# A change to a kernel

A Trainium2 kernel in raw Bass. Each change is traced through the code before it is run; then its result is given, and at the end why.

## The kernel

This version passes the check below. Parts that the changes do not touch are left out, as marked.

~~~python
import concourse.bass as bass
from concourse import mybir
from contextlib import ExitStack
from functools import partial
F32 = mybir.dt.float32
BF16 = mybir.dt.bfloat16
U8 = mybir.dt.uint8
U32 = mybir.dt.uint32
I32 = mybir.dt.int32
ALU = mybir.AluOpType
ACT = mybir.ActivationFunctionType
AX = mybir.AxisListType
P = 128
S = 2048
D = 256
DT = D // P
NT = S // P
# ... lines 18 to 20 left out
SH = 16
NSH = D // SH
GH = 4
NG = NSH // GH
QC = 512
NQ = S // QC
QT = QC // P
DFF = 1024
FT = DFF // P
E = 8
R = 16
EXPERT_TILES = 2 * NT + E - 1
NEG = -1.0e30
EPS = 1e-5
Q_PARTS = (0, 0, 1, 0, 2, 1)
K_PARTS = (0, 1, 0, 2, 0, 1)
# ... lines 37 to 46 stand in the diff
        self.pairs = [len(self.key_tiles(c)) for c in range(NQ)]
        self.pairs_group = sum(self.pairs)
        self.jobs = [self.heads * QT * len(self.max_chunks(QT * c)) for c in range(NQ)]
# ... lines 50 to 63 stand in the diff
    nc.clear_and_free_semaphores(held)
    held.clear()
    nc.all_engine_barrier()
def constants(sb):
    c = {"semaphores": []}
    c["ident"] = sb("ident", [P, P], F32)
    c["ident_bf"] = sb("ident_bf", [P, P], BF16)
    c["eps"] = sb("eps", [P, 1], F32)
# ... lines 72 to 79 stand in the diff
        user = ctx.enter_context(nc.sbuf_tensor("user_mask", [1, CTX], U8))
        rows = ctx.enter_context(nc.sbuf_tensor("mask_rows", [1, 3, S], BF16))
        ones = ctx.enter_context(nc.sbuf_tensor("ones_bf", [P, P], BF16))
        done, s_x, s_user, s_rows, s_store, s_ones, s_ones_set, s_zeros = (
            ctx.enter_context(nc.semaphore(n)) for n in ("const_done", "load_x", "load_mask", "mask_rows",
                                                         "store_masks", "ones", "ones_set", "zeros"))
        block = ctx.enter_context(nc.Block())
        @block.sync
        def _(sp):
            sp.dma_start(user[:, :], t["mask"]).then_inc(s_user, 16)
            sp.dma_start(x_fm[:, :, :], t["x_fm"].rearrange("(t p) n -> p t n", p=P)).then_inc(s_x, 16)
            sp.wait_ge(s_ones, 1)
            sp.dma_start(q_st[ROW_MASK:ROW_MASK + 1, :, :, :], ones[:, :]).then_inc(s_ones_set, 16)
            sp.dma_start(k_st[ROW_MAX:ROW_MAX + 1, :, :, :], ones[:, :]).then_inc(s_ones_set, 16)
            sp.dma_start(x_tok[:, :, :], t["x"].rearrange("(t p) n -> p t n", p=P)).then_inc(s_x, 16)
            sp.wait_ge(s_rows, 5)
            sp.dma_start(masks.rearrange("(o r) n -> o r n", o=1), rows[:, :, :]).then_inc(s_store, 16)
# ... lines 97 to 100 left out
        def _(dve):
            dve.memset(ones[:, :], 1.0).then_inc(s_ones, 1)
            dve.memset(c["zeros"][:, :], 0.0).then_inc(s_zeros, 1)
            dve.memset(rows[:, 0, :], 0.0).then_inc(s_rows, 1)
            dve.memset(rows[:, 1, 0:CTX], 0.0).then_inc(s_rows, 1)
            dve.memset(rows[:, 1, CTX:S], NEG).then_inc(s_rows, 1)
            dve.memset(rows[:, 2, CTX:S], NEG).then_inc(s_rows, 1)
            dve.wait_ge(s_user, 16)
            dve.tensor_scalar(rows[:, 2, 0:CTX], user[:, :], 1.0, -NEG, ALU.subtract,
                              ALU.mult).then_inc(s_rows, 1)
        @block.gpsimd
        def _(pool):
            n = 0
            def fill(dst, value):
                nonlocal n
                pool.memset(dst, value).then_inc(done, 1)
                n += 1
                pool.wait_ge(done, n)
            def select(dst, op, fill_value, base, pattern, mult):
                nonlocal n
                pool.affine_select(out=dst, in_=dst, compare_op=op, fill=fill_value, base=base, pattern=pattern,
                                   channel_multiplier=mult).then_inc(done, 1)
                n += 1
                pool.wait_ge(done, n)
            fill(v_grp[:, :, :, :], 1.0)
            for eye in (c["ident"], c["ident_bf"]):
                fill(eye[:, :], 0.0)
                select(eye[:, :], ALU.not_equal, 1.0, 0, [[-1, P]], 1)
            fill(c["eps"][:, :], EPS)
            off = QC - P
            fill(c["causal_k"][:, :], 0.0)
            select(c["causal_k"][:, :], ALU.is_ge, NEG, -off, [[1, 2 * QC]], -1)
# ... lines 133 to 145 stand in the diff
        self.stat = sb("rn_stat", [P, NT, 6], F32)
        self.mean_var = sb("rn_mean_var", [P, NT, 2], F32)
        self.std = sb("rn_std", [P, NT], F32)
        self.inv = sb("rn_inv", [P, NT], F32)
        self.ps = [pb(f"rn_ps{i}", [P, QC], F32) for i in range(2)] if x_fm is not None else None
        self.s_stat, self.s_mv, self.s_std, self.s_inv, self.s_x, self.s_turn, self.s_fm = map(
            sem, ("rn_stat", "rn_mv", "rn_std", "rn_inv", "rn_x", "rn_turn", "rn_fm"))
        self.per_tile = 3 if gain is not None else 1
    def statistics(self, dve, t):
# ... lines 155 to 157 left out
    def root(self, act, quad):
        q = slice(quad * 4, quad * 4 + 4)
# ... lines 160 to 162 left out
    def scale(self, dve, quad):
        q = slice(quad * 4, quad * 4 + 4)
# ... lines 165 to 167 left out
        for t in range(quad * 4, quad * 4 + 4):
# ... lines 169 to 171 left out
            if self.gain is not None:
# ... lines 173 to 189 left out
def load_stacks(sp, at, g, slot, q_st, k_st, parts_q, parts_k, s_load):
    for n, (qp, kp) in enumerate(zip(Q_PARTS, K_PARTS)):
        rows = slice(n * SH, (n + 1) * SH)
        for st, parts, part, length in ((q_st, parts_q, qp, S), (k_st, parts_k, kp, at.keys)):
            src = parts[part, bass.ds(g * GH * SH, GH * SH), 0:length]
            sp.dma_start(st[rows, bass.ds(slot, 1), :, 0:length],
                         src.rearrange("(o j d) n -> d o j n", d=SH, o=1)).then_inc(s_load, 16)
LOADS = 2 * len(Q_PARTS)
def project(nc, at, name, x_fm, kv_fm, kv_source, w, bias, v_bias, v_tok, parts_q, parts_k, stacks, maxima, s_load,
            mask, cst):
    q_st, k_st = stacks
    units = [(side, m, k, min(QC, n - k)) for m in range(DT) for side, n in ((0, S), (1, at.keys))
             for k in range(0, n, QC)]
    first = len(units) // DT
    NB, NS = 4, 6
    ahead = MaxStream.windows(at)[0]
    PER_UNIT = 4
    def entries_after(u):
        if u < first:
            return range(0)
        done = (u - first) * PER_UNIT
        return range(min(done, len(ahead.entries)), min(done + PER_UNIT, len(ahead.entries)))
    with ExitStack() as ctx:
        def sb(n, shape, dt):
            return ctx.enter_context(nc.sbuf_tensor(f"{name}_{n}", shape, dt))
# ... lines 215 to 217 left out
        w_sb = sb("w", [P, 3, DT, D], F32)
# ... lines 219 to 224 left out
        ps_m = [ctx.enter_context(nc.psum_tensor(f"{name}_psm{i}", [P, QC], F32)) for i in range(2)]
        ps_v = ps_m + [ctx.enter_context(nc.psum_tensor(f"{name}_psv{i}", [P, QC], F32)) for i in range(2)]
        s_product, s_read = sem("product"), sem("read")
# ... lines 228 to 232 left out
        block = ctx.enter_context(nc.Block())
        @block.sync
        def _(sp):
            sp.dma_start(w_sb[:, 0, :, :], w[0].rearrange("(t p) n -> p t n", p=P)).then_inc(s_w, 16)
            sp.dma_start(bias_sb[:, :, :], bias.rearrange("s p t -> p s t")).then_inc(s_w, 16)
            sp.dma_start(w_sb[:, 1, :, :], w[1].rearrange("(t p) n -> p t n", p=P)).then_inc(s_wk, 16)
            if kv_source is not None:
                sp.dma_start(kv_fm[:, :, 0:CTX], kv_source.rearrange("(t p) n -> p t n", p=P)).then_inc(s_kv, 16)
            sp.dma_start(w_sb[:, 2, :, :], w[2].rearrange("(t p) n -> p t n", p=P)).then_inc(s_wv, 16)
            sp.dma_start(vb_sb[:, :], v_bias.to_broadcast((P, D))).then_inc(s_wv, 16)
            for slot in range(2):
                for j in range(GH):
                    sp.dma_start(k_st[ROW_MASK:ROW_MASK + 1, slot, j, 0:at.keys],
                                 mask[:, 0:at.keys]).then_inc(s_mask, 16)
            for u, (side, m, k, n) in enumerate(units):
                sp.wait_ge(s_low, u + 1)
                sp.wait_ge(s_mid, u + 1)
                sp.wait_ge(s_high, u + 1)
                dst = (parts_q, parts_k)[side]
                sp.dma_start(dst[:, m * P:(m + 1) * P, k:k + n].rearrange("s p n -> p s n"),
                             parts[:, u % NS, :, 0:n]).then_inc(s_store[u % NS], 16)
                if u == first - 1:
                    for i in range(NS):
                        sp.wait_ge(s_store[i], 16 * len(range(i, u + 1, NS)))
                    load_stacks(sp, at, 0, 0, q_st, k_st, parts_q, parts_k, s_load)
            for (_, c), x in ahead.turn_at.items():
                maxima.send(sp, 0, c, s_read, x + 1)
            for i in range(NS):
                sp.wait_ge(s_store[i], 16 * len(range(i, len(units), NS)))
            sp.wait_ge(s_mask, 16 * 2 * GH)
        @block.tensor
        def _(pe):
            def entries(some):
                for x in some:
                    if x == 0:
                        pe.wait_ge(s_load, 16 * LOADS)
                        pe.wait_ge(s_mask, 16 * 2 * GH)
                        pe.wait_ge(s_vout, at.tiles)
                    if x >= 2:
                        pe.wait_ge(s_read, x - 1)
                    maxima.product(pe, 0, ahead.entries[x], ps_m[x % 2], s_product)
            def v_tiles():
                for i in range(at.tiles):
# ... lines 276 to 282 stand in the diff
            for u, (side, m, k, n) in enumerate(units):
                if u == S // QC:
                    pe.wait_ge(s_wk, 16)
                    if kv_source is not None:
                        pe.wait_ge(s_kv, 16)
                        pe.wait_ge(s_pad, 1)
                if u == first:
                    pe.wait_ge(s_wv, 32)
                    v_tiles()
                src = (x_fm, kv_fm)[side]
                if u >= NB:
                    pe.wait_ge(s_high, u - NB + 1)
                for t in range(DT):
                    mm = pe.matmul(ps[u % NB][:, 0:n], w_sb[:, side, t, m * P:(m + 1) * P], src[:, t, k:k + n],
                                   start=(t == 0), stop=(t == DT - 1))
                mm.then_inc(s_mm, 1)
                entries(entries_after(u))
            entries(range(entries_after(len(units) - 1).stop, len(ahead.entries)))
        @block.scalar
        def _(act):
            act.wait_ge(s_w, 32)
            for u, (side, m, k, n) in enumerate(units):
# ... lines 305 to 314 left out
        def _(pool):
            if kv_source is not None:
                pool.memset(kv_fm[:, :, CTX:CTXP], 0.0).then_inc(s_pad, 1)
                pool.wait_ge(s_pad, 1)
            for u, (side, m, k, n) in enumerate(units):
# ... lines 320 to 324 left out
        def _(dve):
            def low(u):
                n = units[u][3]
# ... lines 328 to 332 left out
            def entries(some):
                for x in some:
                    dve.wait_ge(s_product, x + 1)
                    maxima.reduce(dve, 0, ahead.entries[x], ps_m[x % 2], s_read, x + 1)
            def v_tiles():
                for i in range(at.tiles):
                    dve.wait_ge(s_vmm, i + 1)
                    dve.tensor_tensor(v_tok[:, i, :], ps_v[i % 4][:, 0:D], vb_sb[:, :],
                                      ALU.add).then_inc(s_vout, 1)
            for u, (side, m, k, n) in enumerate(units):
                if u == first:
# ... lines 344 to 346 left out
                entries(entries_after(u))
                dve.wait_ge(s_exact, u + 1)
                dve.wait_ge(s_high, u + 1)
                if u >= 2:
                    dve.wait_ge(s_low, u - 1)
                dve.tensor_tensor(rest[:, u % 2, 0:n], exact[:, u % 2, 0:n], parts[:, u % NS, 0, 0:n],
                                  ALU.subtract).then_inc(s_rest, 1)
                if u >= 1 and u != first:
                    low(u - 1)
# ... lines 356 to 362 stand in the diff
        for dg in range(groups):
            for c in range(NQ):
                jobs = [(h, a, i, k, n) for h in range(at.heads) for a in range(QT)
                        for i, (k, n) in enumerate(at.max_chunks(QT * c + a))]
                for job in jobs:
                    out.append(("max", dg, c) + job + (job is jobs[-1],))
                    waiting = [(w, due - 1) for w, due in waiting]
                    if waiting and waiting[0][1] <= 0:
                        out.append(waiting.pop(0)[0])
# ... lines 372 to 374 left out
    def windows(cls, at):
        one, two = cls.sequence(at, 1), cls.sequence(at, 2)
        ahead = cls.AHEAD[at.kind]
        return cls(one[:ahead]), cls(two[ahead:ahead + len(one)]), cls(one[ahead:])
    def __init__(self, entries):
        self.entries = entries
        self.turn_at = {e[1:3]: x for x, e in enumerate(entries) if e[0] == "turn"}
    def spread(self, at):
        starts = {(0, c): sum(at.pairs[:c]) for c in range(NQ)}
        starts[(1, 0)] = at.pairs_group
        due = [(max(starts[step] - 1.5, 1), x + 1) for step, x in self.turn_at.items() if step in starts]
        due.append((at.pairs_group, len(self.entries)))
        knots = [(0, 0)]
        while knots[-1][0] < at.pairs_group:
            k0, n0 = knots[-1]
            left = [(k, n) for k, n in due if k > k0]
            knots.append(max(left, key=lambda d: ((d[1] - n0) / (d[0] - k0), d[0])))
# ... lines 392 to 395 left out
        self.places, done = [], 0
        for k in range(at.pairs_group):
# ... lines 398 to 402 left out
            self.places.append(row)
class Maxima:
    def __init__(self, nc, at, name, sb, stacks, cst):
        self.at, self.cst = at, cst
        self.q_st, self.k_st = stacks
        self.columns = at.heads * QT
        self.part = sb(f"{name}_part_max", [P, self.columns, 4], F32)
# ... lines 410 to 414 left out
    def product(self, pe, g, entry, bank, s_product):
        at, q_st, k_st, cst = self.at, self.q_st, self.k_st, self.cst
        dg, c = entry[1:3]
        if entry[0] == "turn":
            pe.wait_ge(self.s_found, (g + dg) * NQ + c + 1)
            pe.transpose(bank[:, :].bitcast(BF16)[0:self.columns, 0:P], self.neg[:, :],
                         cst["ident_bf"][:, :]).then_inc(s_product, 1)
            return
        h, a, i, k, w, last = entry[3:]
        t, slot = QT * c + a, (g + dg) % 2
        out = bank[:, 0:w]
        masked = at.kind == "band" or (at.kind == "causal" and k + w == (t + 1) * P)
        for half in range(at.halves):
            rows = ROW_MASK + 1 if half == 0 else ROWS_SPLIT
            j = at.halves * h + half
            mm = pe.matmul(out, q_st[0:rows, slot, j, t * P:(t + 1) * P], k_st[0:rows, slot, j, k:k + w],
# ... lines 431 to 437 stand in the diff
        mm.then_inc(s_product, 1)
    def reduce(self, dve, g, entry, bank, s_read, count):
        dg, c = entry[1:3]
        n = (g + dg) * NQ + c
        if entry[0] == "turn":
            if not (type(n) is int and n == 0):
                dve.wait_ge(self.s_sent, 16 * self.at.heads * n)
            dve.tensor_copy(self.row[:, :], bank[:, :].bitcast(BF16)[0:self.columns, 0:P]).then_inc(s_read, 1)
            return
        h, a, i, k, w, last = entry[3:]
        dve.tensor_reduce(self.part[:, h * QT + a, i:i + 1], bank[:, 0:w], AX.X, ALU.max).then_inc(s_read, 1)
        if last:
            dve.wait_ge(s_read, count)
            dve.tensor_reduce(self.neg[:, :], self.part[:, :, 0:len(self.at.max_chunks(QT * c))], AX.X, ALU.max,
                              negate=True).then_inc(self.s_found, 1)
            dve.wait_ge(self.s_found, n + 1)
    def send(self, sp, slot, c, s_read, count):
        sp.wait_ge(s_read, count)
        for h in range(self.at.heads):
            sp.dma_start(self.q_st[ROW_MAX:ROW_MAX + 1, bass.ds(slot, 1), self.at.halves * h,
                                   c * QC:(c + 1) * QC],
                         self.row[h * QT:(h + 1) * QT, :]).then_inc(self.s_sent, 16)
def attend(nc, at, name, v_tok, parts_q, parts_k, o_tok, stacks, maxima, s_load, closing, cst, behind):
    scale = float(at.head_dim) ** -0.5
    HEADS, UNITS, HALVES = at.heads, at.units, at.halves
    q_st, k_st, v_grp = stacks
# ... lines 464 to 469 stand in the diff
        def sb(n, shape, dt):
            return ctx.enter_context(nc.sbuf_tensor(f"{name}_{n}", shape, dt))
        def pb(n, shape, dt):
            return ctx.enter_context(nc.psum_tensor(f"{name}_{n}", shape, dt))
        def sem(n):
            cst["semaphores"].append(nc.alloc_semaphore(f"{name}_{n}"))
            return cst["semaphores"][-1]
        inv_den = sb("inv_den", [P, QT, GH, 1], F32)
        o_raw = sb("o_raw", [P, QC], F32)
        prob = sb("prob", [P, 2, HEADS, QC], F32)
        ps_s = [pb(f"ps_s{i}", [P, 2, QC], F32) for i in range(2)]
        ps_m = [pb(f"ps_m{i}", [P, QC], F32) for i in range(2)]
        ps_o = pb("ps_o", [P, QC], F32)
        ps_x = pb("ps_x", [P, QC], F32)
        s_scores = sem("scores")
        s_prob = sem("prob")
# ... lines 486 to 493 left out
        block = ctx.enter_context(nc.Block())
# ... lines 495 to 498 left out
        def slot(g):
            return g % 2
        @block.sync
        def _(sp):
            def group(g, stream, last):
                if not last:
                    sp.wait_ge(s_load, 16 * LOADS * (g + 1))
                    sp.wait_ge(s_pv, 2 + pairs_before(g, 0))
                    load_stacks(sp, at, g + 1, slot(g + 1), q_st, k_st, parts_q, parts_k, s_load)
                for (dg, c), x in stream.turn_at.items():
                    maxima.send(sp, slot(g + dg), c, s_mred, 2 + entries_before(g) + x + 1)
# ... lines 510 to 515 left out
        def _(pool):
# ... lines 517 to 522 left out
            def group(g):
                pool.wait_ge(s_pv, 2 + pairs_before(g, 0))
                for some in (slice(0, V_FIRST), slice(V_FIRST, at.tiles)):
                    pool.tensor_copy(v_grp[:, some, :, 0:SH],
                                     v_tok[:, some, bass.ds(g * GH * SH, GH * SH)]
                                     .rearrange("p t (j d) -> p t j d", d=SH)).then_inc(s_vgrp, 1)
            with pool.Fori(0, NG - 1) as g:
                group(g)
            group(NG - 1)
        @block.tensor
        def _(pe):
            def scores(g, c, k, kt, u, un, between):
                bank = ps_s[k % 2 if UNITS == 1 else u]
                pe.wait_ge(s_prob, un + 1)
# ... lines 537 to 557 stand in the diff
                                       k_st[0:ROW_MAX + 1, bass.ds(slot(g), 1), h, kt * P:(kt + 1) * P],
                                       q_st[0:ROW_MAX + 1, bass.ds(slot(g), 1), h, c * QC:(c + 1) * QC],
                                       start=True, stop=not diag)
                        if diag:
                            off = QC - P - P * (kt - QT * c)
                            mm = pe.matmul(bank[:, hh, :], cst["ident_bf"][:, :],
                                           cst["causal_k"][:, off:off + QC], start=False, stop=True)
                    if hh == 0:
                        between()
                mm.then_inc(s_scores, 1)
            def times_v(g, c, i, k, kt, between):
                if i == 0:
                    pe.wait_ge(s_ocopy, g * NQ + c + 1)
                    if c == 0:
                        pe.wait_ge(s_vgrp, 2 * g + 1)
                if c == (1 if at.kind == "band" else 0) and i == (0 if at.kind == "band" else V_FIRST):
                    pe.wait_ge(s_vgrp, 2 * g + 2)
# ... lines 575 to 590 stand in the diff
                        for j in range(GH):
                            mm = pe.matmul(ps_o[32 * j:32 * j + 32, qs], v_grp[:, kt, j, :],
                                           prob[:, k % 2, j, qs], start=(i == 0 and half == 0),
                                           stop=(i == n - 1), skip_group_check=True)
                        if half == 0:
                            between()
                mm.then_inc(s_pv, 1)
            def turn_out(n):
                pe.wait_ge(s_ocopy, n + 2)
# ... lines 600 to 603 left out
                mm.then_inc(s_turn, 1)
            def group(g, stream, before):
                k = 0
                for c in range(NQ):
                    n = g * NQ + c
                    pe.wait_ge(maxima.s_sent, 16 * HEADS * (n + 1))
                    for i, kt in enumerate(at.key_tiles(c)):
                        places = [partial(entries, g, stream, place) for place in stream.places[k]]
                        for u in range(UNITS):
# ... lines 613 to 624 stand in the diff
                return before
            def entries(g, stream, place):
                for x in place:
                    stream_entry(g, stream, x)
            def stream_entry(g, stream, x):
                ahead = [i for i, e in enumerate(stream.entries) if e[1] == 1]
                if ahead and x == ahead[0]:
                    pe.wait_ge(s_load, 16 * LOADS * (g + 2))
                pe.wait_ge(s_mred, entries_before(g) + x + 1)
                maxima.product(pe, g, stream.entries[x], ps_m[x % 2], s_msc)
            before = None
            for g in range(NG):
                before = group(g, body if g < NG - 1 else end, before)
            times_v(*before, lambda: None)
            turn_out(NG * NQ - 1)
        @block.scalar
        def _(act):
            def copy_o(g, c):
# ... lines 643 to 645 left out
                act.activation(o_raw[:, :], ps_o[:, :], ACT.Copy).then_inc(s_ocopy, 1)
            def group(g, first=False):
                k = 0
                for c in range(NQ):
                    for i in range(at.pairs[c]):
                        pair = pairs_before(g, 0) + k
                        act.wait_ge(s_pv, pair + (2 if k == 0 and at.pairs_group % 2 else 1))
                        for u in range(UNITS):
                            un = UNITS * pair + u
                            act.wait_ge(s_scores, un + 1)
                            bank = ps_s[k % 2 if UNITS == 1 else u]
                            act.activation(prob[:, k % 2, 2 * u:2 * u + 2, :], bank[:, :, :], ACT.Exp,
                                           scale=scale).then_inc(s_prob, 1)
                        if i == 0 and not (first and c == 0):
# ... lines 660 to 664 left out
            group(0, first=True)
# ... lines 666 to 669 left out
        def _(dve):
            def normalise(g, c):
                gg, cc = (g - 1, NQ - 1) if c < 0 else (g, c)
                n = g * NQ + c
                heads = ps_x[:, :].rearrange("p (a j d) -> p a j d", a=QT, j=GH)
                dve.wait_ge(s_turn, n + 2)
                dve.reciprocal(inv_den[:, :, :, :], heads[:, :, :, SH:SH + 1]).then_inc(s_inv, 1)
                dve.wait_ge(s_inv, n + 1)
                dve.tensor_tensor(o_tok[:, cc * QT:(cc + 1) * QT, bass.ds(gg * GH * SH, GH * SH)]
                                  .rearrange("p a (j d) -> p a j d", d=SH), heads[:, :, :, 0:SH],
                                  inv_den[:, :, :, :].to_broadcast((P, QT, GH, SH)), ALU.mult).then_inc(s_norm, 1)
            def group(g, stream, first=False):
                k = 0
                for c in range(NQ):
                    for i in range(at.pairs[c]):
                        for place in stream.places[k]:
                            for x in place:
# ... lines 687 to 693 stand in the diff
            dve.wait_ge(s_norm, 1)
            group(0, body, first=True)
            with dve.Fori(1, NG - 1) as g:
                group(g, body)
            group(NG - 1, end)
            normalise(NG, -1)
def load_closing(sp, wo_sb, bo_sb, gain, s_w, wo, bo, gamma, beta):
    sp.dma_start(wo_sb[:, :, :], wo.rearrange("(t p) n -> p t n", p=P)).then_inc(s_w, 16)
    sp.dma_start(bo_sb[:, :], bo.to_broadcast((P, D))).then_inc(s_w, 16)
    if gamma is not None:
        sp.dma_start(gain[:, 0, :], gamma.to_broadcast((P, D))).then_inc(s_w, 16)
        sp.dma_start(gain[:, 1, :], beta.to_broadcast((P, D))).then_inc(s_w, 16)
def close_attention(nc, name, x_tok, dst, x_fm, o_tok, closing, keep, cst):
    with ExitStack() as ctx:
        def sb(n, shape, dt):
            return ctx.enter_context(nc.sbuf_tensor(f"{name}_{n}", shape, dt))
        def pb(n, shape, dt):
            return ctx.enter_context(nc.psum_tensor(f"{name}_{n}", shape, dt))
# ... lines 712 to 716 left out
        ps_o = [pb(f"pso{i}", [P, QC], F32) for i in range(2)]
# ... lines 718 to 721 left out
        block = ctx.enter_context(nc.Block())
        loads = 16 * (2 if gain is None else 4)
# ... lines 724 to 734 left out
        def _(pe):
            def turn(t):
                if t >= 2:
                    pe.wait_ge(s_fm, t - 1)
                for m in range(DT):
                    mm = pe.transpose(ps_o[t % 2][:, m * P:(m + 1) * P], o_tok[:, t, m * P:(m + 1) * P],
# ... lines 741 to 761 left out
        def _(act):
            def copy(t):
# ... lines 764 to 766 left out
                act.activation(o_fm[:, t % 2, :, :], ps_o[t % 2][:, 0:D].rearrange("p (a b) -> p a b", a=DT),
# ... lines 768 to 790 left out
def gelu_ffn(nc, name, x_tok, z_tok, x_fm, w1, b1, w2, b2, cst):
    with ExitStack() as ctx:
        def sb(n, shape, dt):
            return ctx.enter_context(nc.sbuf_tensor(f"{name}_{n}", shape, dt))
        def pb(n, shape, dt):
            return ctx.enter_context(nc.psum_tensor(f"{name}_{n}", shape, dt))
# ... lines 797 to 808 left out
        block = ctx.enter_context(nc.Block())
# ... lines 810 to 884 left out
def route(nc, name, x_fm, gate_w, gate_b, cols, gates, top, sums, spread, cst, load_more=lambda sp: None):
    lora = cols > E
    with ExitStack() as ctx:
        def sb(n, shape, dt):
            return ctx.enter_context(nc.sbuf_tensor(f"{name}_{n}", shape, dt))
# ... lines 890 to 892 left out
        w_sb = sb("w", [P, DT, cols], F32)
# ... lines 894 to 907 left out
        block = ctx.enter_context(nc.Block())
        @block.sync
        def _(sp):
            sp.dma_start(w_sb[:, :, :], gate_w.rearrange("(t p) n -> p t n", p=P)).then_inc(s_w, 16)
# ... lines 912 to 914 left out
        def _(pe):
            pe.wait_ge(s_w, 32)
            for t in range(NT):
                if t >= 2:
                    pe.wait_ge(s_logit, t - 1)
                for k in range(DT):
                    mm = pe.matmul(ps[t % 2][:, 0:cols], x_fm[:, k, t * P:(t + 1) * P], w_sb[:, k, :],
# ... lines 922 to 987 left out
def lora_ffn(nc, name, x_tok, x_fm, gates, top, sums, spread, wi, bi, wo, bo, lora_b, cst):
    with ExitStack() as ctx:
        def sb(n, shape, dt):
            return ctx.enter_context(nc.sbuf_tensor(f"{name}_{n}", shape, dt))
# ... lines 992 to 1009 left out
        block = ctx.enter_context(nc.Block())
        UNITS = NQ * FT
# ... lines 1012 to 1019 left out
        def _(pe):
            def first(u):
# ... lines 1022 to 1029 left out
            def second(u):
                c, f = divmod(u, FT)
                pe.wait_ge(s_h1, u + 1)
                pe.matmul(ps_h[u % 4][:, :], lb_sb[:, f * P:(f + 1) * P], spread[:, 1, c * QC:(c + 1) * QC],
                          start=False, stop=True, skip_group_check=True).then_inc(s_two, 1)
# ... lines 1035 to 1044 left out
            for u in range(UNITS):
                first(u)
# ... lines 1047 to 1116 left out
def place_tokens(nc, name, x_tok, gates, slots, tile_expert, x_slots, s_zero, s_scatter, cst):
    C = 2 * NT
    with ExitStack() as ctx:
        def sb(n, shape, dt):
            return ctx.enter_context(nc.sbuf_tensor(f"{name}_{n}", shape, dt))
# ... lines 1122 to 1124 left out
        before = sb("before", [P, P], F32)
# ... lines 1126 to 1131 left out
        tiles = sb("tiles", [P, E], F32)
# ... lines 1133 to 1141 left out
        block = ctx.enter_context(nc.Block())
        @block.tensor
        def _(pe):
# ... lines 1145 to 1147 left out
            pe.matmul(ps_before[:, 0:C * E], before[:, :], flat, start=True, stop=True).then_inc(s_count, 1)
        @block.vector
        def _(dve):
# ... lines 1151 to 1173 left out
            link(dve.tensor_reduce(tiles[:, :], over[:, :, :], AX.X, ALU.add))
            link(dve.tensor_copy(end[:, 0:1], tiles[:, 0:1]))
            for e in range(1, E):
                link(dve.tensor_tensor(end[:, e:e + 1], end[:, e - 1:e], tiles[:, e:e + 1], ALU.add))
            link(dve.tensor_tensor(base[:, :], end[:, :], tiles[:, :], ALU.subtract))
# ... lines 1179 to 1188 left out
            link(dve.tensor_tensor(
                past[:, :, :],
                ladder[0:1, 0:EXPERT_TILES].rearrange("p (n o) -> p n o", o=1).to_broadcast((1, EXPERT_TILES, E)),
                end[0:1, :].rearrange("p (o e) -> p o e", o=1).to_broadcast((1, EXPERT_TILES, E)), ALU.is_ge))
# ... lines 1193 to 1196 left out
        def _(pool):
            pool.memset(ones[:, :], 1.0).then_inc(s_const, 1)
            pool.wait_ge(s_const, 1)
            pool.memset(before[:, :], 1.0).then_inc(s_const, 1)
            pool.wait_ge(s_const, 2)
            pool.affine_select(out=before[:, :], in_=before[:, :], compare_op=ALU.is_ge, fill=0.0, base=-1,
# ... lines 1203 to 1206 left out
            for c in range(C):
                pool.indirect_dma_start(x_slots, bass.IndirectOffsetOnAxis(slots[:, c:c + 1], 0),
# ... lines 1209 to 1217 left out
def expert_ffn(nc, name, x_tok, top, slots, tile_expert, x_slots, y_slots, weights, s_weights, s_scatter, out, cst):
# ... lines 1219 to 1222 left out
    with ExitStack() as ctx:
        def sb(n, shape, dt):
            return ctx.enter_context(nc.sbuf_tensor(f"{name}_{n}", shape, dt))
# ... lines 1226 to 1233 left out
        part = sb("part", [P, 2, NT], F32)
# ... lines 1235 to 1249 left out
        s_part, s_first, s_sum, s_out = map(sem, ("part", "first", "sum", "out"))
        s_two = [sem(f"two{i}") for i in range(DEPTH)]
        norm = RowNorm(nc, name, sb, None, sem, x_tok, None, cst)
        block = ctx.enter_context(nc.Block())
        N = EXPERT_TILES
        def rows(dram, i):
            return dram[bass.ds(i * P, P), :]
        def expert_of(engine, i):
            return engine.value_load(tile_expert[0:1, bass.ds(i, 1)], min_val=0, max_val=E - 1)
        @block.sync
        def _(sp):
            def load(i):
                sp.dma_start(x_rows[:, :], rows(x_slots, i)).then_inc(s_row, 16)
            def store(i):
                sp.wait_ge(s_y, i + 2)
                sp.dma_start(rows(y_slots, i), y_rows[:, :]).then_inc(s_stored, 16)
# ... lines 1266 to 1280 left out
        def _(pe):
            def turn_x(i, first=False):
                pe.wait_ge(s_row, 16 * (i + 1))
                if not first:
# ... lines 1285 to 1288 left out
            def up(i, first=False):
                e = expert_of(pe, i)
                pe.wait_ge(s_xcol, i + 1)
                if not first:
                    pe.wait_ge(s_hrow, HALF * i)
                for hh in range(HALF):
                    for m in range(DT):
                        mm = pe.matmul(ps_h[hh][:, :], x_cols[:, m, :],
                                       w1_sb[:, bass.ds(e, 1), m, hh * QC:(hh + 1) * QC],
                                       start=(m == 0), stop=(m == DT - 1))
                    mm.then_inc(s_up, 1)
            def turn_h(i, first=False):
                for hh in range(HALF):
                    pe.wait_ge(s_hrow, HALF * i + hh + 1)
                    if not first:
                        pe.wait_ge(s_hcol, FT * i + FH * hh - FH)
                    for f in range(FH):
                        mm = pe.transpose(ps_t[hh][:, f * P:(f + 1) * P], h_rows[:, hh, f * P:(f + 1) * P],
                                          cst["ident"][:, :])
                    mm.then_inc(s_hturn, 1)
            def down(i, e):
                pe.wait_ge(s_y, i + 1)
                pe.wait_ge(s_hcol, FT * (i + 1))
                for f in range(FT):
                    mm = pe.matmul(ps_y[:, 0:D], h_cols[:, f, :], w2_sb[:, bass.ds(e, 1), f, :],
                                   start=(f == 0), stop=(f == FT - 1))
                mm.then_inc(s_down, 1)
            turn_x(0, first=True)
            pe.wait_ge(s_weights, 16 * EXPERT_LOADS)
            up(0, first=True)
            turn_x(1)
            turn_h(0, first=True)
# ... lines 1321 to 1331 left out
        def _(act):
            def copy_x(i, first=False):
                act.wait_ge(s_xturn, i + 1)
                if not first:
# ... lines 1336 to 1338 left out
            def relu(i, first=False):
                e = expert_of(act, i)
                if not first:
                    act.wait_ge(s_down, i)
                for f in range(FT):
                    act.wait_ge(s_hturn, HALF * i + f // FH + 1)
                    act.activation(h_cols[:, f, :], ps_t[f // FH][:, f % FH * P:(f % FH + 1) * P], ACT.Relu,
                                   bias=b1_sb[:, bass.ds(e, 1), f]).then_inc(s_hcol, 1)
            copy_x(0, first=True)
            act.wait_ge(s_weights, 16 * EXPERT_LOADS)
            copy_x(1)
            relu(0, first=True)
# ... lines 1351 to 1357 left out
        def _(pool):
# ... lines 1359 to 1361 left out
            for t in range(NT):
                if t >= DEPTH:
                    pool.wait_ge(s_sum, t - DEPTH + 1)
                for s in range(2):
                    pool.indirect_dma_start(y_two[:, t % DEPTH, s, :], None, y_slots,
                                            bass.IndirectOffsetOnAxis(slots[:, 2 * t + s:2 * t + s + 1], 0))\
                        .then_inc(s_two[t % DEPTH], 16)
        @block.vector
        def _(dve):
            dve.tensor_scalar(part[:, 1, :], top[:, :], 1.0, None, ALU.add).then_inc(s_part, 1)
            dve.wait_ge(s_part, 1)
            dve.reciprocal(part[:, 0, :], part[:, 1, :]).then_inc(s_part, 1)
            dve.wait_ge(s_part, 2)
            dve.tensor_tensor(part[:, 1, :], part[:, 0, :], top[:, :], ALU.mult).then_inc(s_part, 1)
            dve.wait_ge(s_weights, 16 * EXPERT_LOADS)
            def copy_h(i, first=False):
                for hh in range(HALF):
                    dve.wait_ge(s_up, HALF * i + hh + 1)
                    if not first:
                        dve.wait_ge(s_hturn, HALF * i + hh - 1)
                    dve.tensor_copy(h_rows[:, hh, :], ps_h[hh][:, :]).then_inc(s_hrow, 1)
            def add_bias(i):
# ... lines 1384 to 1386 left out
                dve.tensor_tensor(y_rows[:, :], ps_y[:, 0:D], b2_sb[:, bass.ds(e, 1), :]
                                  .rearrange("p o n -> p (o n)"), ALU.add).then_inc(s_y, 1)
            copy_h(0, first=True)
# ... lines 1390 to 1394 left out
            for t in range(NT):
                dve.wait_ge(s_two[t % DEPTH], 32 * (t // DEPTH + 1))
                dve.scalar_tensor_tensor(out=x_tok[:, t, :], in0=y_two[:, t % DEPTH, 0, :],
                                         scalar=part[:, 0, t:t + 1], in1=x_tok[:, t, :], op0=ALU.mult,
                                         op1=ALU.add).then_inc(s_first, 1)
                dve.wait_ge(s_first, t + 1)
                dve.scalar_tensor_tensor(out=x_tok[:, t, :], in0=y_two[:, t % DEPTH, 1, :],
                                         scalar=part[:, 1, t:t + 1], in1=x_tok[:, t, :], op0=ALU.mult,
# ... lines 1403 to 1408 left out
def decoder_kernel(nc, t, out):
    nc.disable_value_cache = True
    with ExitStack() as ctx:
        def sb(name, shape, dt, c=ctx):
            return c.enter_context(nc.sbuf_tensor(name, shape, dt))
        parts_q = nc.dram_tensor("parts_q", (3, D, S), BF16).ap()
        parts_k = nc.dram_tensor("parts_k", (3, D, S), BF16).ap()
        masks = nc.dram_tensor("key_masks", (3, S), BF16).ap()
        x_slots = nc.dram_tensor("x_slots", (EXPERT_TILES * P, D), F32).ap()
        y_slots = nc.dram_tensor("y_slots", (EXPERT_TILES * P, D), F32).ap()
        s_zero = nc.alloc_semaphore("slots_cleared")
        x_tok = sb("x_tok", [P, NT, D], F32)
        x_fm = sb("x_fm", [P, DT, S], F32)
        cst = constants(sb)
# ... lines 1423 to 1429 stand in the diff
                s_load, s_closing = (nc.alloc_semaphore(f"{name}_{n}") for n in ("load_stacks", "load_closing"))
                cst["semaphores"] += [s_load, s_closing]
                o_tok = sb(f"{name}_o_tok", [P, NT, D], F32, c)
                v_tok = sb(f"{name}_v", [P, at.tiles, D], F32, c)
                maxima = Maxima(nc, at, name, lambda n, shape, dt: sb(n, shape, dt, c), (q_st, k_st), cst)
                with ExitStack() as cc:
                    kv = x_fm if kv_source is None else sb(f"{name}_ctx", [P, DT, at.keys], F32, cc)
                    project(nc, at, f"{name}_proj", x_fm, kv, kv_source, t[f"{name}_w"], t[f"{name}_bqk"],
                            t[f"{name}_bv"], v_tok, parts_q, parts_k, (q_st, k_st), maxima, s_load,
# ... lines 1439 to 1441 left out
                gain = sb(f"{name}_gain", [P, 2, D], F32, c) if gamma is not None else None
                closing = (wo_sb, bo_sb, gain, s_closing, t[f"{name}_wo"], t[f"{name}_bo"], gamma, beta)
                attend(nc, at, f"{name}_att", v_tok, parts_q, parts_k, o_tok, (q_st, k_st, v_grp), maxima,
# ... lines 1445 to 1451 left out
        with ExitStack() as c:
            z_tok = sb("z_tok", [P, NT, D], F32, c)
            attention(Attention("band", S, 32), "a0", None, 0, 1, z_tok, t["gamma"], t["beta"],
# ... lines 1455 to 1457 left out
        attention(Attention("causal", CTXP, 16), "x0", t["ctx_fm"], 1, 1, x_tok)
        clear_semaphores(nc, cst["semaphores"])
        with ExitStack() as c:
# ... lines 1461 to 1463 left out
            spread = sb("l0_spread", [P, 2, S], F32, c)
# ... lines 1465 to 1468 left out
        attention(Attention("full", S, 16), "a1", None, 0, 2, x_tok)
        clear_semaphores(nc, cst["semaphores"])
        attention(Attention("full", CTXP, 16), "x1", t["ctx_fm"], 2, 1, x_tok)
        shared.close()
# ... lines 1473 to 1489 left out
def _layout(inputs):
    import numpy as np
    a = {k: np.asarray(v) for k, v in inputs.items()}
# ... lines 1493 to 1514 left out
    w = a[p + "qkv_w"].reshape(NSH, 3, SH, D).transpose(1, 3, 0, 2).reshape(3, D, D)
    b = a[p + "qkv_b"].reshape(NSH, 3, SH).transpose(1, 0, 2).reshape(3, D)
# ... lines 1517 to 1523 left out
def kernel(**inputs):
# ... lines 1525 to 1529 left out
    for name, a in _layout(inputs).items():
        a = np.ascontiguousarray(a)
        arrays[f"in_{name}"] = a
        t[name] = nc.dram_tensor(f"in_{name}", a.shape, mybir.dt.from_np(a.dtype), kind="ExternalInput").ap()
    out = nc.dram_tensor("out", (S, D), F32, kind="ExternalOutput").ap()
    decoder_kernel(nc, t, out)
    r = run_bass_kernel_spmd(nc, [arrays], core_ids=[0])
    return r.results[0]["out"].reshape(1, S, D)
~~~

## The check

Each version is built for the chip and then run in the instruction-level simulator with its race detector on. The run must end, and the outputs must be finite and agree with the reference within bounds. A version can fail by a data race, a semaphore race, a deadlock, NaN or inf, wrong values, a read of memory that it has not written, or a refusal by the build. The simulator fills memory that was never written with NaN and refuses most reads of bytes that still belong to an earlier tile.

## Change 1, to the kernel above

~~~diff
--- before.py
+++ after.py
@@ -37,10 +37,11 @@
 ROWS_SPLIT = SH * len(Q_PARTS)
 ROW_MASK, ROW_MAX = ROWS_SPLIT, ROWS_SPLIT + 1
 BAND = 64
+BAND_PARTS = ((0, P, 0), (P, 3 * P, 0), (3 * P, QC, P))
 class Attention:
     def __init__(self, kind, keys, head_dim):
         self.kind, self.keys, self.head_dim = kind, keys, head_dim
-        self.tiles = keys // P
+        self.tiles = keys // P + (1 if kind == "band" else 0)
         self.halves = head_dim // SH
         self.heads = GH // self.halves
         self.units = self.heads // 2
@@ -50,14 +51,18 @@
         self.jobs_group = sum(self.jobs)
     def key_tiles(self, c):
         if self.kind == "band":
-            return [-1, 0, 1]
+            return list(range(QT // 2))
         if self.kind == "causal":
             return list(range(min(self.tiles, QT * (c + 1))))
         return list(range(self.tiles))
+    def key_start(self, i):
+        if self.kind == "band":
+            return min(max(i * P - BAND, 0), self.keys - P)
+        return i * P
     def max_chunks(self, t):
         if self.kind == "band":
-            lo, hi = max(t - 1, 0), min(t + 2, NT)
-            return [(lo * P, (hi - lo) * P)]
+            lo, hi = max(t * P - BAND, 0), min((t + 1) * P + BAND, S)
+            return [(lo, hi - lo)]
         end = min(self.keys, (t + 1) * P) if self.kind == "causal" else self.keys
         return [(k, min(QC, end - k)) for k in range(0, end, QC)]
 def clear_semaphores(nc, held):
@@ -72,8 +77,8 @@
     c["zeros"] = sb("zeros", [P, D], F32)
     c["causal_k"] = sb("causal_k", [P, 2 * QC], BF16)
     c["causal_q"] = sb("causal_q", [P, QC], BF16)
-    c["band_k"] = sb("band_k", [P, 5, P], BF16)
-    c["band_q"] = sb("band_q", [P, 3 * P], BF16)
+    c["band_k"] = sb("band_k", [P, 3, QC], BF16)
+    c["band_q"] = sb("band_q", [P, 2 * P], BF16)
     return c
 def prepare(nc, t, c, x_tok, x_fm, masks, q_st, k_st, v_grp):
     with ExitStack() as ctx:
@@ -133,13 +138,19 @@
             fill(c["causal_q"][:, :], 0.0)
             select(c["causal_q"][:, :], ALU.is_ge, NEG, off, [[-1, QC]], 1)
             fill(c["band_k"][:, :, :], 0.0)
-            fill(c["band_k"][:, 3, :], NEG)
-            for i, r in enumerate((-1, 0, 1)):
-                select(c["band_k"][:, i, :], ALU.is_ge, NEG, BAND - P * r, [[1, P]], -1)
-                select(c["band_k"][:, i, :], ALU.is_ge, NEG, BAND + P * r, [[-1, P]], 1)
+            fill(c["band_k"][BAND:P, 1, 0:P], NEG)
+            fill(c["band_k"][0:BAND, 2, 3 * P:QC], NEG)
+            for v in range(3):
+                for b in range(4):
+                    block = c["band_k"][:, v, b * P:(b + 1) * P]
+                    shift = BAND if (v, b) in ((1, 0), (2, 3)) else 0
+                    if b % 2 == 0:
+                        select(block, ALU.is_ge, NEG, shift, [[-1, P]], 1)
+                    else:
+                        select(block, ALU.is_ge, NEG, shift, [[1, P]], -1)
             fill(c["band_q"][:, :], 0.0)
-            select(c["band_q"][:, :], ALU.is_ge, NEG, BAND - P, [[1, 3 * P]], -1)
-            select(c["band_q"][:, :], ALU.is_ge, NEG, BAND + P, [[-1, 3 * P]], 1)
+            select(c["band_q"][:, :], ALU.is_ge, NEG, 0, [[1, 2 * P]], -1)
+            select(c["band_q"][:, :], ALU.is_ge, NEG, 2 * BAND, [[-1, 2 * P]], 1)
 class RowNorm:
     def __init__(self, nc, name, sb, pb, sem, x_tok, x_fm, cst, gain=None):
         self.x_tok, self.x_fm, self.cst, self.gain = x_tok, x_fm, cst, gain
@@ -276,7 +287,8 @@
                     if i >= 4:
                         pe.wait_ge(s_vout, i - 3)
                     for t in range(DT):
-                        mm = pe.matmul(ps_v[i % 4][:, 0:D], kv_fm[:, t, i * P:(i + 1) * P], w_sb[:, 2, t, :],
+                        mm = pe.matmul(ps_v[i % 4][:, 0:D], kv_fm[:, t, at.key_start(i):at.key_start(i) + P],
+                                       w_sb[:, 2, t, :],
                                        start=(t == 0), stop=(t == DT - 1))
                     mm.then_inc(s_vmm, 1)
             pe.wait_ge(s_w, 32)
@@ -356,7 +368,7 @@
             low(len(units) - 1)
             entries(range(entries_after(len(units) - 1).stop, len(ahead.entries)))
 class MaxStream:
-    AHEAD = {"full": 84, "causal": 64, "band": 16}
+    AHEAD = {"full": 84, "causal": 64, "band": 28}
     @staticmethod
     def sequence(at, groups):
         out, waiting = [], []
@@ -431,7 +443,7 @@
                            start=(half == 0), stop=(half == at.halves - 1 and not masked))
         if masked:
             if at.kind == "band":
-                m = cst["band_q"][:, k - (t - 1) * P:k - (t - 1) * P + w]
+                m = cst["band_q"][:, k - t * P + BAND:k - t * P + BAND + w]
             else:
                 m = cst["causal_q"][:, QC - w:QC]
             mm = pe.matmul(out, cst["ident_bf"][:, :], m, start=False, stop=True)
@@ -464,6 +476,7 @@
     _, body, end = MaxStream.windows(at)
     total = len(body.entries)
     V_FIRST = 6 if at.kind == "band" else 2
+    TURN_AT = 1 if at.kind == "band" else 2
     body.spread(at)
     end.spread(at)
     with ExitStack() as ctx:
@@ -537,21 +550,18 @@
                 for hh in range(2):
                     h = 2 * u + hh
                     if at.kind == "band":
-                        for a in range(QT):
-                            t = QT * c + a
-                            inside = 0 <= t + kt < NT
-                            key = (t + kt if inside else t) * P
-                            qs = slice(c * QC + a * P, c * QC + (a + 1) * P)
-                            out = bank[:, hh, a * P:(a + 1) * P]
+                        t = QT * c + 2 * kt
+                        edge = 1 if t == 0 else 2 if t + 2 == NT else 0
+                        pe.matmul(bank[:, hh, :], cst["ident_bf"][:, :], cst["band_k"][:, edge, :], start=True,
+                                  stop=False)
+                        for n, (lo, hi, q0) in enumerate(BAND_PARTS):
+                            key, qs = at.key_start(t + n), t * P + q0
                             for half in range(HALVES):
                                 rows = ROW_MAX + 1 if half == 0 else ROWS_SPLIT
                                 j = HALVES * h + half
-                                pe.matmul(out, k_st[0:rows, bass.ds(slot(g), 1), j, key:key + P],
-                                          q_st[0:rows, bass.ds(slot(g), 1), j, qs],
-                                          start=(half == 0), stop=False)
-                            mm = pe.matmul(out, cst["ident_bf"][:, :],
-                                           cst["band_k"][:, kt + 1 if inside else 3, :],
-                                           start=False, stop=True)
+                                mm = pe.matmul(bank[:, hh, lo:hi], k_st[0:rows, bass.ds(slot(g), 1), j, key:key + P],
+                                               q_st[0:rows, bass.ds(slot(g), 1), j, qs:qs + hi - lo],
+                                               start=False, stop=(half == HALVES - 1), skip_group_check=True)
                     else:
                         diag = at.kind == "causal" and kt >= QT * c
                         mm = pe.matmul(bank[:, hh, :],
@@ -575,16 +585,13 @@
                 pe.wait_ge(s_prob, 2 + UNITS * (pairs_before(g, 0) + k + 1))
                 n = at.pairs[c]
                 if at.kind == "band":
-                    for a in range(QT):
-                        t = QT * c + a
-                        key = t + kt if 0 <= t + kt < NT else t
+                    t = QT * c + 2 * kt
+                    for part, (lo, hi, q0) in enumerate(BAND_PARTS):
+                        a = 2 * kt * P + q0
                         for j in range(GH):
-                            mm = pe.matmul(ps_o[32 * j:32 * j + 32, a * P:(a + 1) * P], v_grp[:, key, j, :],
-                                           prob[:, k % 2, j // HALVES, a * P:(a + 1) * P],
-                                           start=(i == 0 and a == 0), stop=(i == n - 1),
-                                           skip_group_check=True)
-                        if a == QT // 2 - 1:
-                            between()
+                            mm = pe.matmul(ps_o[32 * j:32 * j + 32, a:a + hi - lo], v_grp[:, t + part, j, :],
+                                           prob[:, k % 2, j // HALVES, lo:hi], start=(i == 0 and part == 0),
+                                           stop=(i == n - 1), skip_group_check=True)
                 else:
                     for half in range(2):
                         qs = slice(half * QC // 2, (half + 1) * QC // 2)
@@ -613,12 +620,12 @@
                             scores(g, c, k, kt, u, UNITS * (pairs_before(g, 0) + k) + u, places[u])
                         if UNITS == 1:
                             places[1]()
+                        if before is None or at.kind == "band":
+                            places[2]()
                         if before is not None:
                             times_v(*before, places[2])
-                        else:
-                            places[2]()
                         places[3]()
-                        if i == 2 and n > 0:
+                        if i == TURN_AT and n > 0:
                             turn_out(n - 1)
                         before = (g, c, i, k, kt)
                         k += 1
@@ -687,7 +694,7 @@
                                 count = entries_before(g) + x + 1
                                 dve.wait_ge(s_msc, count)
                                 maxima.reduce(dve, g, stream.entries[x], ps_m[x % 2], s_mred, 2 + count)
-                        if i == 2 and not (first and c == 0):
+                        if i == TURN_AT and not (first and c == 0):
                             normalise(g, c - 1)
                         k += 1
             dve.wait_ge(s_mred, 2)
@@ -1423,7 +1430,7 @@
         shared = ctx.enter_context(ExitStack())
         q_st = sb("q_st", [P, 2, GH, S], BF16, shared)
         k_st = sb("k_st", [P, 2, GH, S], BF16, shared)
-        v_grp = sb("v_grp", [P, NT, GH, 2 * SH], F32, shared)
+        v_grp = sb("v_grp", [P, NT + 1, GH, 2 * SH], F32, shared)
         prepare(nc, t, cst, x_tok, x_fm, masks, q_st, k_st, v_grp)
         def attention(at, name, kv_source, mask, keep, dst, gamma=None, beta=None, behind=lambda sp: None):
             with ExitStack() as c:
~~~

### Trace

1. The diff, hunk by hunk.
- Attention: `BAND_PARTS` is new. Band `tiles` goes from 16 to 17, `key_tiles` from 3 to 2 per chunk. `key_start` is new, and band `max_chunks` narrows to 192 or 256 columns.
- constants: `band_k` becomes [P, 3, 512], `band_q` [P, 256]. The prepare hunk refills them on Pool.
- project: the V product slices `kv_fm` at `key_start(i)`.
- MaxStream: band `AHEAD` goes from 16 to 28 entries. `product` reindexes `band_q`.
- attend: `TURN_AT`; scores seed the bank with the mask, then add three parts; `times_v` uses three parts and drops `between`; `places[2]` moves in front of `times_v`; `normalise` moves to `TURN_AT`.
- decoder_kernel: `v_grp` has 17 tiles.

2. Geometry of the key tiles. Queries of a pair start at t*128, and tiles t, t+1, t+2 start at -64, 64, 192 relative to that. Query q needs keys q-64..q+64, so tile t serves queries 0..127, tile t+1 serves 0..255, and tile t+2 serves 128..255. This is exactly `((0, P, 0), (P, 3 * P, 0), (3 * P, QC, P))`.

3. Masks. Block 0 has key p-64 and query j, so p >= j is kept: base 0, `[[-1, P]], 1`. Block 1 has key p+64, so p <= j is kept: `[[1, P]], -1`. Blocks 2 and 3 repeat this for query 128+j. At t = 0 tile 0 is clamped to keys 0..127; keys 64..127 belong to tile 1 as well, and `fill(c["band_k"][BAND:P, 1, 0:P], NEG)` removes them, with shift 64 for the rest. At t = 14 tile 16 is clamped to 1920, and `0:BAND` of block 3 in variant 2 removes keys 1920..1983, which tile 15 covers. Nothing is counted twice. The local name `block` inside the Pool function does not disturb the outer decorator.

4. `band_q`: column col is key t*128-64+col. Kept where col-p >= 0 and 128-col+p >= 0, matching bases 0 and `2 * BAND`. For t = 0, k = 0 and w = 192, giving columns 64..255; for t = 15, k = 1856, giving 0..191. In bounds.

5. V tiles. `i` runs 0..16; the last start is 1920, within `x_fm`. Tile 16 uses `ps_v[0]`, which is `ps_m[0]`; entry 0 waits `s_vout, at.tiles` = 17. Closed. In attend, chunk 0 reads tiles 0..4 and `V_FIRST` is 6; chunk 1 reads 4..8 after `2 * g + 2`.

6. Scores and P·V in PSUM. The mask matmul starts each 512-column bank, and the parts add over all of it. For `ps_o`, part 0 of i = 0 clears a quadrant's bits and writes columns 0..127; part 1 adds there and overwrites 128..255, whose bits are clear; part 2 adds. For i = 1, columns 256..383 are overwritten first, then added to. The Trainium skill's PSUM page states that a matmul without `first_mm` adds where the bit is set and overwrites where it is clear, which fits. How the check treats the mask matmul's group, opened without `skip_group_check` and then continued by matmuls that carry it, is not printed.

7. attend's pipeline. There are 8 pairs per group, an even number, so `k % 2` alternates across groups. `turn_out(n - 1)` at i = 1 waits `s_ocopy` n+1, the same count that `times_v` of i = 0 has just awaited. Does a next-group entry, waiting for `s_load`, sit before the last `times_v` of the previous group at k = 0? A body of 36 entries over 8 pairs puts about 4.5 at k = 0, and the first dg = 1 entry is near x = 7. It does not.

8. The larger `AHEAD` in project. Band has 2 heads, so each chunk gives 2*4*1 = 8 max entries, and a turn follows some d jobs later; the line setting d is left out. In the old version turn (0,0) had to be within the first 16 entries, since attend's PE waits `maxima.s_sent` for chunk 0 before any entry of its own. It sits at index 8+d, so d <= 7. Turn (0,1) is then at 16+d+1, at most 24. With 28 entries it is in `ahead`; with 16 it was not.

9. When does that turn run? Units number 16 with `first` = 8, and `entries_after(u)` gives 4 entries per unit: u = 8 gets 0..3, u = 12 gets 16..19, u = 13 gets 20..23, u = 14 gets 24..27. So turn (0,1), index 17..24, runs between u = 12 and u = 14, inside the unit loop.

10. What does it wait for? In `reduce`, n = (0+0)*4 + 1 = 1, so the exemption for n == 0 fails and VectorE executes `dve.wait_ge(self.s_sent, 16 * self.at.heads * n)`, that is 32. Only `send` increments `s_sent`, on the SP queue: `for (_, c), x in ahead.turn_at.items(): maxima.send(...)`. That loop stands after the whole unit loop on SP.

11. SP's unit loop executes `sp.wait_ge(s_low, u + 1)` for every u up to 15, so `s_low` must reach 16 before the first send. VectorE calls `entries(entries_after(u))` at the head of iteration u and `low(u - 1)` after it. Take d = 2: index 19, u = 12. VectorE has issued `low` only through unit 10, so `s_low` reaches 11. SP stops at u = 11 waiting for 12. VectorE waits for `s_sent` 32, which SP would send four units later. The same holds at u = 13 and u = 14.

12. Could something else release it? The body of `low` is left out, but its calls are on VectorE and `dve.wait_ge(s_low, u - 1)` shows its count per unit. The skill says VectorE is strict FIFO, so no later `low` can overtake the blocked reduce. No other printed queue calls `send` in project.

13. Does the same pattern hold for the other kinds? Full has 64 entries per chunk, so of 84 only turn (0,0) is ahead, with n = 0. Causal's second turn, if ahead, is far beyond the 4-per-unit allotment and runs in the trailing `entries(range(...))` after `low(len(units) - 1)`, when SP can finish its stores. Old band had only n = 0. The cycle is new with 28.

14. Weighing: geometry, masks, PSUM bits and the attend pipeline close. The fault is the first attention's project block, where VectorE waits for a send that SP issues only after VectorE's own later `low` results. It holds on every schedule and comes before attend. The remaining doubt is the unseen delay d, bounded above by step 8. The forecast is a deadlock.

Verdict before the run: it deadlocks (chance of passing: 6 in 100).

### Result

The version deadlocked.

~~~text
DeadlockException: Deadlock detected!
simulate(): machine quiescent with 43 timeline(s) still parked — deadlock:
  core 0 I-276: parked on SemWait { wait: SyncWait { sync_type: semaphore, id: 121, ant_name: Some("a0_proj_low"), wait_mode: sem_ge_imm, wait_value: Some(13), wait_reg: None }, receive_overhead_ns: 0 }
  core 0 I-485: parked on SemWait { wait: SyncWait { sync_type: semaphore, id: 114, ant_name: Some("a0_proj_read"), wait_mode: sem_ge_imm, wait_value: Some(22), wait_reg: None }, receive_overhead_ns: 29 }
~~~

## Why change 1 failed

Another version passed the same check. Against the failing version:

~~~diff
--- before.py
+++ after.py
@@ -256,6 +256,9 @@
                     sp.dma_start(k_st[ROW_MASK:ROW_MASK + 1, slot, j, 0:at.keys],
                                  mask[:, 0:at.keys]).then_inc(s_mask, 16)
             for u, (side, m, k, n) in enumerate(units):
+                for (_, c), x in ahead.turn_at.items():
+                    if x in entries_after(u):
+                        maxima.send(sp, 0, c, s_read, x + 1)
                 sp.wait_ge(s_low, u + 1)
                 sp.wait_ge(s_mid, u + 1)
                 sp.wait_ge(s_high, u + 1)
@@ -267,7 +270,8 @@
                         sp.wait_ge(s_store[i], 16 * len(range(i, u + 1, NS)))
                     load_stacks(sp, at, 0, 0, q_st, k_st, parts_q, parts_k, s_load)
             for (_, c), x in ahead.turn_at.items():
-                maxima.send(sp, 0, c, s_read, x + 1)
+                if x >= entries_after(len(units) - 1).stop:
+                    maxima.send(sp, 0, c, s_read, x + 1)
             for i in range(NS):
                 sp.wait_ge(s_store[i], 16 * len(range(i, len(units), NS)))
             sp.wait_ge(s_mask, 16 * 2 * GH)
@@ -553,7 +557,7 @@
                         t = QT * c + 2 * kt
                         edge = 1 if t == 0 else 2 if t + 2 == NT else 0
                         pe.matmul(bank[:, hh, :], cst["ident_bf"][:, :], cst["band_k"][:, edge, :], start=True,
-                                  stop=False)
+                                  stop=True)
                         for n, (lo, hi, q0) in enumerate(BAND_PARTS):
                             key, qs = at.key_start(t + n), t * P + q0
                             for half in range(HALVES):
@@ -561,7 +565,7 @@
                                 j = HALVES * h + half
                                 mm = pe.matmul(bank[:, hh, lo:hi], k_st[0:rows, bass.ds(slot(g), 1), j, key:key + P],
                                                q_st[0:rows, bass.ds(slot(g), 1), j, qs:qs + hi - lo],
-                                               start=False, stop=(half == HALVES - 1), skip_group_check=True)
+                                               start=False, stop=True, skip_group_check=True)
                     else:
                         diag = at.kind == "causal" and kt >= QT * c
                         mm = pe.matmul(bank[:, hh, :],
~~~

The fault is a wait cycle in the project block of `a0`. `"band": 28` puts turn (0,1) into the entries that run during the unit loop. When VectorE reduces it, `n` is 1 and `dve.wait_ge(self.s_sent, 16 * self.at.heads * n)` needs 32. Only `send` raises `s_sent`, and SP calls it after the whole unit loop, which needs `s_low` up to 16.

The message fits. The wait for `a0_proj_read` 22 is likely TensorE's `pe.wait_ge(s_read, x - 1)` at x = 23. Entry 22 had passed its wait for 21, so entry 21 was the unread one, likely turn (0,1). Entries 20 to 23 belong to u = 13, where VectorE has issued `low` only through unit 11. `s_low` is then 12, and SP waits for 13 at u = 12.

The earlier kernel had the same late send loop. There `AHEAD` of 16 protected it, because this turn has 16 jobs and one turn before it, so index 17 or more.

The repair sends inside the loop `if x in entries_after(u)`, before that unit's waits. The trailing loop keeps only later turns. This cures the order. The same diff also sets `stop=True` on the band mask matmul and on every part matmul of `scores` in `attend`; those lines have no part in this wait cycle. The waits are real semaphore waits, so a chip would hang as well (not run). The rule comes from the code; the Trainium skill's hang page lists unsatisfiable waits as a cause.

The trace in hindsight. The forecast was right. Steps 10 and 11 decided it: `s_sent` 32 against SP's `s_low` waits.

Step 11's "Take d = 2" was only an example. The message points to index 21, so d is likely 4 and the stop came at u = 13 with SP waiting for 13.

Step 13's "Full has 64 entries per chunk" holds for keys `S`; the call `Attention("full", CTXP, 16)` was not counted, and `CTXP` is not printed. Step 7 rested on left-out parts of `spread`, step 8 on the unseen delay, and step 12 on the left-out body of `low`. The result settles the delay as likely 4. On step 6's doubt, the message comes from `simulate()`, so the build had not refused that group; whether the later `stop=True` lines were needed is not shown, since the run stopped in `project`.

To carry over. When a look-ahead window grows, find the first entry newly inside it that waits for another queue. Check that this queue can signal before needing anything the waiting engine issues later.
